# A change to a kernel

A Trainium2 kernel in raw Bass. Each change is traced through the code before it is run; then its result is given, and at the end why.

## The inputs

The reference program's inputs, by name, type and shape:

~~~text
x: float32 [1250, 1024]
src: int32 [20000]
dst: int32 [20000]
L0_gnn_W: float32 [4, 1024, 256]
L0_gnn_a_l: float32 [4, 256]
L0_gnn_a_r: float32 [4, 256]
L0_ffn_rail_maker: float32 [4, 64, 16, 16]
L0_ffn_rail_up_proj: float32 [4, 64, 64, 16]
L0_ffn_w_cproj: float32 [1024, 16384]
L1_gnn_W: float32 [1024, 1024]
L1_gnn_b: float32 [1024]
L1_ffn_w1s: float32 [1024, 256]
L1_ffn_w2s: float32 [1024, 256]
L1_ffn_w3s: float32 [256, 1024]
L1_ffn_W1: float32 [8, 1024, 256]
L1_ffn_W2: float32 [8, 1024, 256]
L1_ffn_W3: float32 [8, 256, 1024]
L1_ffn_Wg: float32 [1024, 8]
~~~

## The kernel

This version passes the check below. Parts that the changes do not touch are left out, as marked.

~~~python
from contextlib import ExitStack
import concourse.bass as bass
from concourse import mybir
F32 = mybir.dt.float32
F32R = mybir.dt.float32r
F16 = mybir.dt.float16
I32 = mybir.dt.int32
U16 = mybir.dt.uint16
ALU = mybir.AluOpType
ACT = mybir.ActivationFunctionType
AX = mybir.AxisListType
NODES = 1250
DIM = 1024
EDGES = 20000
HEADS = 4
P = 125
TILES = NODES // P
# ... lines 18 to 23 left out
BANK = 512
# ... lines 25 to 39 left out
XN_UP = 256.0
# ... lines 41 to 46 left out
PICKS = 16
# ... lines 48 to 54 left out
    def sb(self, name, shape, dt):
        return self.ctx.enter_context(self.nc.sbuf_tensor(f"{self.stage}_{name}", shape, dt))
    def ps(self, name, shape):
        return self.ctx.enter_context(self.nc.psum_tensor(f"{self.stage}_{name}", shape, F32))
    def sem(self, name):
        semaphore = self.nc.alloc_semaphore(f"{self.stage}_{name}")
        self.spent.append(semaphore)
        return semaphore
# ... lines 63 to 74 left out
def opening(nc, ident, room, counts, ct, cnt, deg, indeg, X_all, x, w, a_l, a_r, z_d, el, er, src, dst, maker, up, combs, scales, spare, eps):
    OCTETS = RAILS // 8
    LATE = 6
    X = X_all[0:P]
    with ExitStack() as ctx:
# ... lines 80 to 94 left out
        begin, before = c.sb("begin", [TILES, 1], F32), c.sb("before", [TILES, TILES], F32)
# ... lines 96 to 102 left out
        mean_var, std, rstd = c.sb("mean_var", [P, TILES, 2], F32), c.sb("std", [P, TILES], F32), c.sb("rstd", [P, TILES], F32)
        xn = c.sb("xn", [P, DIM], F32)
# ... lines 105 to 120 left out
        peaks, tops = c.sb("peaks", [128, OCTETS], F32), c.sb("tops", [128, OCTETS + 1], F32)
# ... lines 122 to 144 left out
        stat_set, std_set, rstd_set, xn_set = c.sem("stat_set"), c.sem("std_set"), c.sem("rstd_set"), c.sem("xn_set")
# ... lines 146 to 158 left out
        with nc.Block() as block:
# ... lines 160 to 187 left out
            def _(pool):
# ... lines 189 to 206 left out
                nc.gpsimd.memset(tops[:, OCTETS:OCTETS + 1], TINY).then_inc(tops_set, 1)
                nc.gpsimd.memset(w_tops[:, KT:KT + 1], TINY).then_inc(w_tops_set, 1)
                pool.wait_ge(w_summed, KT)
                nc.gpsimd.partition_all_reduce(w_tops[:, 0:KT], w_sums[:], 128, bass.bass_isa.ReduceOp.max).then_inc(w_tops_set, 1)
                for t in range(TILES):
# ... lines 212 to 215 left out
                    if t == 0:
                        pool.wait_ge(peaks_set, OCTETS)
                        nc.gpsimd.partition_all_reduce(tops[:, 0:OCTETS], peaks[:], 128, bass.bass_isa.ReduceOp.max).then_inc(tops_set, 1)
            @block.vector
            def _(dve):
# ... lines 221 to 242 left out
                nc.vector.tensor_scalar(reach[:], least, begin[:, 0:1], float(P), ALU.subtract, ALU.is_lt).then_inc(step, 1)
# ... lines 244 to 256 left out
                nc.vector.tensor_tensor(span[:], last[:], low[:], ALU.subtract).then_inc(step, 1)
# ... lines 258 to 282 left out
                def normalise(t):
                    if t >= 1:
                        dve.wait_ge(x_turned, t)
                    nc.vector.tensor_scalar(xn[:], X[:, t, :], mean_var[:, t, 0:1], rstd[:, t:t + 1],
                                            ALU.subtract, ALU.mult).then_inc(xn_set, 1)
# ... lines 288 to 302 left out
                def comb_scales():
                    dve.wait_ge(tops_set, 2)
                    nc.vector.tensor_reduce(peak[:], tops[:], AX.X, ALU.max).then_inc(scale_step, 1)
# ... lines 306 to 316 left out
                def comb_lo():
                    dve.wait_ge(hi_set, 1)
                    nc.vector.scalar_tensor_tensor(combs["lo"][:].rearrange("p o h f -> p (o h f)"),
                                                   comb.rearrange("p o f -> p (o f)"), up_scale[:, 0:1].bitcast(F32),
                                                   combs["hi"][:].rearrange("p o h f -> p (o h f)"), ALU.mult,
                                                   ALU.subtract).then_inc(lo_set, 1)
# ... lines 323 to 331 left out
                def w_lo(k):
                    dve.wait_ge(w_hi_set, k + 1)
                    nc.vector.scalar_tensor_tensor(wz_of[k]["lo"], wz[:, k, :], w_up[:, 0:1].bitcast(F32), wz_of[k]["hi"],
                                                   ALU.mult, ALU.subtract).then_inc(w_lo_set, 1)
                def x_lo(n):
                    for h in range(2):
                        dve.wait_ge(xt_hi_set, 2 * n + h + 1)
                        nc.vector.tensor_tensor(xt_of[n % 2]["lo"][:, 4 * h:4 * h + 4, :],
                                                ps_t[:, h, :].rearrange("p (k f) -> p k f", f=128)[:, :, 0:P],
                                                xt_of[n % 2]["hi"][:, 4 * h:4 * h + 4, :], ALU.subtract).then_inc(xt_lo_set, 1)
# ... lines 342 to 397 left out
            def _(pe):
                def turn(t):
                    pe.wait_ge(xn_set, t + 1)
# ... lines 401 to 496 left out
            def _(act):
                def root(n, lo, hi):
                    act.wait_ge(stat_set, 2 * n + 2)
                    nc.scalar.activation(std[:, lo:hi], mean_var[:, lo:hi, 1], ACT.Sqrt, bias=eps_down[:],
                                         scale=XN_UP ** -2).then_inc(std_set, 1)
                def w_sum(k):
                    act.wait_ge(wz_in[k], 16)
                    if k >= 2:
                        act.wait_ge(w_summed, k - 1)
                    nc.scalar.activation(w_junk[k % 2], wz[:, k, :], ACT.Abs, accum_out=w_sums[:, k:k + 1]).then_inc(w_summed, 1)
                def w_hi(k):
                    if k >= 2:
                        act.wait_ge(w_lo_set, k - 1)
                    nc.scalar.activation(wz_of[k]["hi"], wz[:, k, :], ACT.Copy, scale=w_up[:, 0:1].bitcast(F32)).then_inc(w_hi_set, 1)
# ... lines 511 to 517 left out
                def z_copy(t, half):
# ... lines 519 to 522 left out
                    nc.scalar.activation(z[:, half * BANK:(half + 1) * BANK], ps_z[:, half, :], ACT.Copy,
                                         scale=z_down[0:P, 0:1]).then_inc(z_set, 1)
# ... lines 525 to 535 left out
                for b in range(2):
                    up_of = nc.scalar.activation(upb[:, :, b, :], up_c.rearrange("p o (h k) -> p (o h) k", h=HEADS), ACT.Copy,
                                                 scale=side[:, b:b + 1])
                up_of.then_inc(spread_set, 1)
                for r in range(8):
                    mk_of = nc.scalar.activation(mk[:, :, r, :], mk_c.rearrange("p o (h i) -> p (o h) i", h=HEADS), ACT.Copy,
                                                 scale=own[:, r, 0:1])
# ... lines 543 to 545 left out
                for t in range(TILES):
# ... lines 547 to 579 left out
                    if t == 1:
                        act.wait_ge(scale_step, 3)
                        nc.scalar.activation(combs["hi"][:].rearrange("p o h f -> p (o h f)"), comb.rearrange("p o f -> p (o f)"),
                                             ACT.Copy, scale=up_scale[:, 0:1].bitcast(F32)).then_inc(hi_set, 1)
def attention(nc, X, ident, ct, cnt, z_d, el, er, deg, dis, stat_parts, spare, mean_var, std, rstd, rstd_up, eps, ps, rows_d):
    HALF_T = TILES // 2
# ... lines 586 to 590 left out
    with ExitStack() as ctx:
# ... lines 592 to 628 left out
        def maximum(dve, n):
# ... lines 630 to 635 left out
            nc.vector.tensor_tensor_reduce(junk[to], row_a[:, h, :], no_edge[m % 2], 1.0, FAR,
                                           ALU.subtract, ALU.max, max_el[:, t, h:h + 1]).then_inc(maxed, 1)
        def mask(act, m):
            if m >= 2:
                act.wait_ge(maxed, used_masks(m - 2))
            nc.scalar.activation(no_edge[m % 2], cnt[:, m % TILES, :], ACT.Relu, bias=far[:], scale=FAR).then_inc(edgeless, 1)
        def columns_of(dve, lo, hi, done):
# ... lines 643 to 647 left out
            nc.vector.tensor_tensor(col_a[at], er[at], peak[at], ALU.subtract).then_inc(cols_set, 1)
            nc.vector.scalar_tensor_tensor(col_b[at], er[at], SLOPE, peak[at], ALU.mult, ALU.subtract).then_inc(cols_set, 1)
        with nc.Block() as block:
# ... lines 651 to 671 left out
            def _(act):
# ... lines 673 to 677 left out
                nc.scalar.activation(root[:], deg[:], ACT.Sqrt, bias=1.0).then_inc(root_set, 1)
# ... lines 679 to 719 left out
        used, taken, inv_step = c.sem("wt_used"), c.sem("att_taken"), c.sem("inv_step")
        parts_set, layer_set, std_set, rstd_set = c.sem("parts_set"), c.sem("layer_set"), c.sem("std_set"), c.sem("rstd_set")
        xn = [spare[1][0:P, k * DIM:(k + 1) * DIM] for k in range(2)]
        xn_set = c.sem("xn_set")
# ... lines 724 to 728 left out
        with nc.Block() as block:
# ... lines 730 to 754 left out
            def _(dve):
# ... lines 756 to 771 left out
                def take(g):
# ... lines 773 to 786 left out
                    for d in range(HALF_T):
                        b = bank(g, d)
                        to = X[:, half * HALF_T + d, h * HEAD_F:(h + 1) * HEAD_F]
                        nc.vector.scalar_tensor_tensor(to, ps_o[:, b, 0:HEAD_F], inv[:, b:b + 1], to,
                                                       ALU.mult, ALU.add).then_inc(taken, 1)
                def pair_stats(g, d):
                    if d == 0:
                        dve.wait_ge(taken, HALF_T * (g + 1))
# ... lines 795 to 824 left out
                nc.vector.tensor_scalar(rstd_up[:, 0:HALF_T], rstd[:, 0:HALF_T], XN_UP, None, ALU.mult).then_inc(rstd_set, 1)
                dve.wait_ge(rstd_set, 2)
                for t in range(2):
                    nc.vector.tensor_scalar(xn[t], X[:, t, :], mean_var[:, t, 0:1], rstd_up[:, t:t + 1],
                                            ALU.subtract, ALU.mult).then_inc(xn_set, 1)
                dve.wait_ge(xn_set, 2)
            @block.scalar
            def _(act):
                for m in range(STEPS + 1):
                    if m < STEPS:
# ... lines 835 to 839 left out
                        nc.scalar.activation(low(m), row_b[:, h, half * HALF:(half + 1) * HALF], ACT.Identity,
                                             bias=el_low[:, s, h:h + 1]).then_inc(low_set, 1)
# ... lines 842 to 856 left out
                nc.scalar.activation(std[:, 0:HALF_T], mean_var[:, 0:HALF_T, 1], ACT.Sqrt, bias=eps[:]).then_inc(std_set, 1)
            @block.tensor
            def _(pe):
                pe.wait_ge(ones_set, 1)
                for m, (h, half, s) in enumerate(body):
# ... lines 862 to 868 left out
                    if m == LATE_LINES:
                        pe.wait_ge(cols_set, 12)
                        pe.wait_ge(taken, 4 * HALF_T)
# ... lines 872 to 879 left out
                    for d in range(HALF_T):
                        n = g * HALF_T + d
                        if s == 0 and n >= BANKS:
                            pe.wait_ge(taken, n - BANKS + 1)
# ... lines 884 to 886 left out
def rails(nc, X, mean_var, rstd, rstd_up, ident, combs, scales, cproj, stat_parts, w_land, row, next_scales, w_next, bias, std, eps, rooms, xt_d, ps):
    W = 2 * P
    K4 = HEADS
    OCTETS = RAILS // 8
    HALF_T = TILES // 2
# ... lines 892 to 895 left out
    SOURCE_A = ("a11", "a11", "a21", "a11", "a22", "a11", "a12")
    SOURCE_W = ("b11", "b22", "b12", "b11", "b11", "b22", "b21")
    SCALE = (0, 1, 1, 1, 2, 1, 2)
    BLOCK = {"a11": (0, 0), "a12": (1, 0), "a21": (0, 1), "a22": (1, 1)}
    AT = {"b11": (0, 0), "b12": (0, 1), "b21": (1, 0), "b22": (1, 1)}
    HIDDEN = {1: "a12", 4: "a21", 5: "a11", 6: "a22"}
    PARTS = ((0, 0, 2), (2, 4, 5), (0, 2, 4))
    TOP = {"b12": 0, "b11": 1, "b22": 2, "b21": 3}
    END = UNITS - 1
    END_A = ("a21", "a22", "a21", "a22", "a11", "a12", "a11", "a12")
    END_W = ("b12", "b11", "b22", "b21", "b22", "b21", "b12", "b11")
    END_AT = {"b12": (0, 1), "b11": (1, 1), "b22": (0, 0), "b21": (1, 0)}
# ... lines 908 to 910 left out
    with ExitStack() as ctx:
# ... lines 912 to 916 left out
        hid = [{n: c.sb(f"hid_{n}{k}", [128, HEADS, WN], F16) for n in ("hi", "lo")} for k in range(2)]
        acc = c.sb("acc", [128, 3, HALF_T, BANK], F32)
        acc1, acc6, acc7 = [acc[0:P, k] for k in range(3)]
        w = [{n: rooms[k][:, i * 1024:(i + 1) * 1024].bitcast(F16).rearrange("p (k d) -> p k d", k=K4)
              for i, n in enumerate(("hi", "lo"))} for k in range(2)]
        flat = [w_land[k][:].rearrange("p k d -> p (k d)") for k in range(2)]
        b_of = {n: flat[i // 2][:, (i % 2) * 2048:(i % 2 + 1) * 2048].rearrange("p (k d) -> p k d", k=K4)
                for i, n in enumerate(("b11", "b12", "b22", "b21"))}
        lent = acc[:].rearrange("p a t d -> p (a t d)")
        xn = [rooms[1][0:P, k * DIM:(k + 1) * DIM] for k in range(2)] + [lent[0:P, 0:DIM]]
        stage = [{n: lent[:, 2 * DIM + (2 * k + i) * 500:2 * DIM + (2 * k + i + 1) * 500].bitcast(F16)
                  .rearrange("p (o f) -> p o f", o=OCTETS) for i, n in enumerate(("hi", "lo"))} for k in range(STAGES)]
        sums, tops = c.sb("sums", [128, 4], F32), c.sb("tops", [128, 4], F32)
        bound, two = c.sb("bound", [128, 3], F32), c.sb("two", [128, 3], I32)
        w_scale, out_scale = c.sb("w_scale", [128, 3], I32), c.sb("out_scale", [128, 3], F32)
# ... lines 932 to 937 stand in the diff
        stored = [c.sem(f"xt_stored{k}") for k in range(STAGES)]
        blank, summed, top_set, step, scale_set = [c.sem(n) for n in ("acc_blank", "w_summed", "w_top_set", "scale_step", "scale_set")]
        gelu_set = {n: c.sem(f"{n}_set") for n in BLOCK}
        h_sum, s_set, t_set = c.sem("h_sum"), c.sem("s_set"), c.sem("t_set")
        a_hi_set, a_lo_set, w_hi_set, w_lo_set = [c.sem(n) for n in ("a_hi_set", "a_lo_set", "w_hi_set", "w_lo_set")]
        acc_sum, acc_used, joined = c.sem("acc_sum"), c.sem("acc_used"), c.sem("joined")
        parts_set, layer_set, std_set, new_rstd = c.sem("parts_set"), c.sem("layer_set"), c.sem("std_set"), c.sem("new_rstd")
# ... lines 945 to 947 left out
        next_part = {n: w_land[k][:].rearrange("p k d -> p (k d)").bitcast(F16).rearrange("p (k d) -> p k d", k=KT)
                     for k, n in enumerate(("hi", "lo"))}
# ... lines 950 to 967 left out
        def quarter_of(half, cols):
            return X[:, half * HALF_T:(half + 1) * HALF_T, cols * BANK:(cols + 1) * BANK]
# ... lines 970 to 976 left out
        with nc.Block() as block:
            @block.sync
            def _(sp):
# ... lines 980 to 1007 left out
                for name in ("b11", "b12", "b22", "b21"):
# ... lines 1009 to 1022 left out
                sp.dma_start(row[:], bias.partition_broadcast(128)).then_inc(row_in, 16)
                def body(u, left):
# ... lines 1025 to 1031 left out
                    w_load("b22", u)
                    sp.wait_ge(w_lo_set, 7 * u + 3)
                    w_load("b12", u + 1, at)
# ... lines 1035 to 1043 left out
                    w_load("b11", u + 1, at)
                    sp.wait_ge(w_lo_set, 7 * u + 6)
                    w_load("b22", u + 1, at)
                    sp.wait_ge(w_lo_set, 7 * u + 7)
                    w_load("b21", u + 1, at)
                for u in range(END):
                    body(u, END - u)
                sp.wait_ge(a_lo_set, 14 * END + 4)
                next_load(4, 6)
                sp.wait_ge(a_lo_set, 14 * END + 6)
                next_load(6, KT)
            @block.gpsimd
            def _(pool):
                def spread_top(name, u):
                    pool.wait_ge(summed, 4 * u + TOP[name] + 1)
# ... lines 1059 to 1066 stand in the diff
                nc.gpsimd.memset(acc[:], 0.0).then_inc(blank, 1)
                def body(u, b, left):
                    spread_top("b21", u)
                    for name in ("b12", "b11", "b22"):
                        spread_top(name, u + 1)
                over_units(pool, body)
                spread_top("b21", END)
                pool.wait_ge(next_blank, 1)
                nc.gpsimd.memset(next_tops[:, KT + 1:KT + 2], TINY).then_inc(next_tops_set, 1)
                pool.wait_ge(next_peaks_set, KT + 1)
                nc.gpsimd.partition_all_reduce(next_tops[:, 0:KT + 1], next_peaks[:], 128, bass.bass_isa.ReduceOp.max)\
                    .then_inc(next_tops_set, 1)
            @block.scalar
            def _(act):
                def x_hi(t):
                    act.wait_ge(xt_turned, t + 1)
                    if t >= STAGES:
                        act.wait_ge(stored[t % STAGES], 32)
                    nc.scalar.copy(by_four(stage[t % STAGES]["hi"]), turned(t)).then_inc(xt_hi_set, 1)
                def w_sum(name, u, spent, free):
                    act.wait_ge(w_in[name], 32 * u + 16 if name == "b22" else 16 * u + 16)
# ... lines 1088 to 1095 stand in the diff
                    bank, lo, hi = PARTS[j]
                    act.wait_ge(h_sum, before + j + 1)
                    if j == 0 and room is not None:
                        act.wait_ge(a_lo_set, room)
                    if j == 0 and junk_of is not None:
                        act.wait_ge(summed, junk_of)
                    if hi - lo == 2:
                        source = ps[:, 5 + bank:7 + bank, 0:2 * W].rearrange("p a (h f) -> p a h f", h=2)
# ... lines 1104 to 1107 left out
                    nc.scalar.activation(to, source, ACT.Gelu, scale=scales["gelu"][:, 0:1]).then_inc(gelu_set[name], 1)
                def a_hi(u, q, b, piece):
# ... lines 1110 to 1116 left out
                    nc.scalar.activation(hid[(q + b) % 2]["hi"][:, :, PIECES[piece]], raw[SOURCE_A[q]][:, :, PIECES[piece]], ACT.Copy,
                                         scale=scales["hidden"][:, 0:1]).then_inc(a_hi_set, 1)
                def w_hi(u, q, b):
# ... lines 1120 to 1122 left out
                    elif q == 5:
                        act.wait_ge(w_in["b22"], 32 * u + 32)
# ... lines 1125 to 1130 left out
                    nc.scalar.activation(w[(q + b) % 2]["hi"], b_of[SOURCE_W[q]], ACT.Copy,
                                         scale=w_scale[:, k:k + 1].bitcast(F32)).then_inc(w_hi_set, 1)
                def end_a_hi(p):
                    n, turn = 7 * END + p, 7 * END + A_TURN[p]
                    for piece in range(2):
# ... lines 1136 to 1138 left out
                        nc.scalar.activation(hid[(p + 1) % 2]["hi"][:, :, PIECES[piece]], raw[END_A[p]][:, :, PIECES[piece]],
                                             ACT.Copy, scale=scales["hidden"][:, 0:1]).then_inc(a_hi_set, 1)
                def end_w_hi(p):
                    n, k = 7 * END + p, END_SCALE[p]
                    act.wait_ge(w_in[END_W[p]], 32 * END + 16 if END_W[p] == "b22" else 16 * END + 16)
                    act.wait_ge(scale_set, 3 * END + k + 1)
                    act.wait_ge(acc_sum, 5 * n + 5)
                    act.sem_inc(act_tick, 1)
                    nc.scalar.activation(w[(p + 1) % 2]["hi"], b_of[END_W[p]], ACT.Copy,
                                         scale=w_scale[:, k:k + 1].bitcast(F32)).then_inc(w_hi_set, 1)
                def next_hi(lo, hi):
                    act.wait_ge(next_scale_set, 1)
                    act.wait_ge(w_lo_set, 7 * END + 6)
# ... lines 1152 to 1170 stand in the diff
                x_hi(TILES - 1)
# ... lines 1172 to 1177 stand in the diff
                def body(u, b, left):
                    for q in range(7):
                        if q < 6:
                            a_hi(u, q + 1, b, 0)
                            a_hi(u, q + 1, b, 1)
                            if isinstance(u, int) and u == 0 and q == 0:
                                for j in range(3):
                                    gelu("a22", j, 6, None, None)
                            else:
                                w_hi(u, q + 1, b)
                        elif left > 1:
# ... lines 1189 to 1194 left out
                        if q == 0:
                            w_sum("b21", u, "a12", 14 * u + 2)
                        if q == 1:
                            for j in range(3):
                                gelu("a12", j, 12 * u + 9, 14 * u + 2, 4 * u + 4)
                        if q == 2:
                            w_sum("b12", u + 1, "a21", 14 * u + 8)
                        if q == 4:
                            for j in range(3):
                                gelu("a21", j, 12 * u + 12, 14 * u + 8, 4 * u + 5)
                            w_sum("b11", u + 1, "a22", 14 * u + 12)
                        if q == 5:
                            for j in range(3):
                                gelu("a11", j, 12 * u + 15, 14 * u + 14, None)
                            w_sum("b22", u + 1, "a22", 14 * u + 12)
# ... lines 1210 to 1215 left out
                w_sum("b21", END, "a12", 14 * END + 2)
                end_w_hi(2)
                for j in range(3):
                    gelu("a12", j, 12 * END + 9, 14 * END + 2, 4 * END + 4)
# ... lines 1220 to 1226 left out
                nc.scalar.activation(std[:, HALF_T:TILES], mean_var[:, HALF_T:TILES, 1], ACT.Sqrt, bias=eps[:]).then_inc(std_set, 1)
            @block.vector
            def _(dve):
# ... lines 1230 to 1232 left out
                def attention_out():
                    sums = ps[0:P, 3:8, :]
                    nc.vector.tensor_scalar(total[:], sums[:, :, HEAD_F], 1e-30, None, ALU.max).then_inc(inv_step, 1)
# ... lines 1236 to 1238 left out
                    for d in range(HALF_T):
                        to = X[:, HALF_T + d, (HEADS - 1) * HEAD_F:HEADS * HEAD_F]
                        nc.vector.scalar_tensor_tensor(to, sums[:, d, 0:HEAD_F], inv[:, d:d + 1], to, ALU.mult, ALU.add).then_inc(taken, 1)
                def late_stats():
                    dve.wait_ge(taken, HALF_T)
                    for t in range(HALF_T, TILES):
                        nc.vector.bn_stats(stat_parts[:, t, 1, :], X[:, t, BANK:2 * BANK]).then_inc(late_parts, 1)
                def late_layer_of():
                    dve.wait_ge(late_parts, HALF_T)
                    for t in range(HALF_T, TILES):
                        ag = nc.vector.bn_aggr(mean_var[:, t, :], stat_parts[:, t, :, :])
                    ag.then_inc(late_layer, 1)
                def late_rstd_of():
                    dve.wait_ge(late_std, 1)
                    nc.vector.reciprocal(rstd[:, HALF_T:TILES], std[:, HALF_T:TILES]).then_inc(late_rstd, 1)
# ... lines 1254 to 1259 stand in the diff
                    nc.vector.tensor_scalar(xn[t % 3], X[:, t, :], mean_var[:, t, 0:1], rstd_up[:, t:t + 1],
                                            ALU.subtract, ALU.mult).then_inc(xn_set, 1)
                def x_lo(t):
                    dve.wait_ge(xt_hi_set, t + 1)
# ... lines 1264 to 1270 stand in the diff
                        nc.vector.scalar_tensor_tensor(bound[:, 1:2], tops[:, 0:1], bound[:, 0:1], tops[:, 2:3], ALU.add,
                                                       ALU.add).then_inc(step, 1)
                    else:
                        nc.vector.tensor_tensor(bound[:, 2:3], bound[:, 1:2], tops[:, 3:4], ALU.add).then_inc(step, 1)
                    dve.wait_ge(step, 6 * u + 2 * k + 1)
                    nc.vector.tensor_scalar(two[:, k:k + 1], bound[:, k:k + 1].bitcast(I32), EXPONENT, None, ALU.bitwise_and)\
                        .then_inc(step, 1)
# ... lines 1278 to 1281 left out
                def end_scale_of(k):
                    dve.wait_ge(top_set, 4 * END + (2, 4)[k])
                    nc.vector.scalar_tensor_tensor(bound[:, k:k + 1], tops[:, 2 * k:2 * k + 1], TINY, tops[:, 2 * k + 1:2 * k + 2],
# ... lines 1285 to 1292 left out
                def end_a_lo(p):
                    part, turn = hid[(p + 1) % 2], 7 * END + A_TURN[p]
                    for piece in range(2):
                        dve.wait_ge(a_hi_set, 2 * turn + piece + 1)
                        nc.vector.scalar_tensor_tensor(part["lo"][:, :, PIECES[piece]], raw[END_A[p]][:, :, PIECES[piece]],
                                                       scales["hidden"][:, 0:1], part["hi"][:, :, PIECES[piece]],
                                                       ALU.mult, ALU.subtract).then_inc(a_lo_set, 1)
                def end_w_lo(p):
                    part, k = w[(p + 1) % 2], END_SCALE[p]
                    dve.wait_ge(w_hi_set, 7 * END + W_TURN[p] + 1)
                    nc.vector.scalar_tensor_tensor(part["lo"], b_of[END_W[p]], w_scale[:, k:k + 1].bitcast(F32), part["hi"],
                                                   ALU.mult, ALU.subtract).then_inc(w_lo_set, 1)
# ... lines 1305 to 1315 left out
                def a_lo(u, q, b, piece):
                    n = 7 * u + q
                    dve.wait_ge(a_hi_set, 2 * n + piece + 1)
                    part = hid[(q + b) % 2]
                    nc.vector.scalar_tensor_tensor(part["lo"][:, :, PIECES[piece]], raw[SOURCE_A[q]][:, :, PIECES[piece]],
                                                   scales["hidden"][:, 0:1], part["hi"][:, :, PIECES[piece]],
                                                   ALU.mult, ALU.subtract).then_inc(a_lo_set, 1)
                def w_lo(u, q, b):
# ... lines 1324 to 1326 left out
                    nc.vector.scalar_tensor_tensor(part["lo"], b_of[SOURCE_W[q]], w_scale[:, k:k + 1].bitcast(F32), part["hi"],
                                                   ALU.mult, ALU.subtract).then_inc(w_lo_set, 1)
                def s3(u):
                    dve.wait_ge(gelu_set["a21"], 3 * u + 3)
                    dve.wait_ge(a_lo_set, 14 * u + 4)
                    nc.vector.tensor_tensor(raw["a11"][:], raw["a11"][:], raw["a21"][:], ALU.subtract).then_inc(s_set, 1)
# ... lines 1333 to 1336 left out
                def s2(u):
                    dve.wait_ge(a_lo_set, 14 * u + 6)
                    nc.vector.tensor_tensor(raw["a11"][:], raw["a22"][:], raw["a11"][:], ALU.subtract).then_inc(s_set, 1)
                def s4(u):
                    dve.wait_ge(gelu_set["a12"], 3 * u + 3)
                    dve.wait_ge(a_lo_set, 14 * u + 10)
                    nc.vector.tensor_tensor(raw["a11"][:], raw["a12"][:], raw["a11"][:], ALU.subtract).then_inc(s_set, 1)
                def t3(u):
                    dve.wait_ge(w_in["b12"], 16 * u + 16)
                    dve.wait_ge(w_in["b22"], 32 * u + 16)
                    dve.wait_ge(summed, 4 * u + 3)
                    nc.vector.tensor_tensor(b_of["b22"], b_of["b22"], b_of["b12"], ALU.subtract).then_inc(t_set, 1)
                def t1(u):
                    dve.wait_ge(t_set, 4 * u + 1)
                    nc.vector.tensor_tensor(b_of["b12"], b_of["b12"], b_of["b11"], ALU.subtract).then_inc(t_set, 1)
                def t2(u):
                    dve.wait_ge(w_lo_set, 7 * u + 1)
                    dve.wait_ge(t_set, 4 * u + 2)
                    nc.vector.tensor_tensor(b_of["b11"], b_of["b22"], b_of["b11"], ALU.add).then_inc(t_set, 1)
                def t4(u):
                    dve.wait_ge(w_in["b21"], 16 * u + 16)
                    dve.wait_ge(w_lo_set, 7 * u + 4)
                    nc.vector.tensor_tensor(b_of["b11"], b_of["b21"], b_of["b11"], ALU.subtract).then_inc(t_set, 1)
# ... lines 1360 to 1392 left out
                def next_lo(lo, hi):
                    for k in range(lo, hi):
                        dve.wait_ge(next_hi_set, k + 1)
                        nc.vector.scalar_tensor_tensor(next_part["lo"][:, k, :], next_land[k],
                                                       next_scales["w_up"][:, 0:1].bitcast(F32), next_part["hi"][:, k, :],
                                                       ALU.mult, ALU.subtract).then_inc(next_lo_set, 1)
                def parts_of(t, half):
                    nc.vector.bn_stats(stat_parts[:, t, half, :], X[:, t, half * BANK:(half + 1) * BANK]).then_inc(parts_set, 1)
                def layer_of(lo, hi):
                    for t in range(lo, hi):
                        ag = nc.vector.bn_aggr(mean_var[:, t, :], stat_parts[:, t, :, :])
# ... lines 1404 to 1425 stand in the diff
                scale_of(0, 0)
                x_lo(8)
# ... lines 1428 to 1438 stand in the diff
                def body(u, b, left):
                    for q in range(7):
                        if q < 6:
                            a_lo(u, q + 1, b, 0)
                            a_lo(u, q + 1, b, 1)
                        elif left > 1:
                            a_lo(u + 1, 0, 1 - b, 0)
                            a_lo(u + 1, 0, 1 - b, 1)
# ... lines 1447 to 1449 left out
                        if isinstance(u, int) and u == 0 and q == 0:
                            pass
                        elif q < 6:
                            w_lo(u, q + 1, b)
                        elif left > 1:
# ... lines 1455 to 1487 left out
                join(quarter_of(0, 1), quarter_of(1, 1), 0)
                end_scale_of(1)
                join(acc6, acc1, 0)
                join(quarter_of(0, 0), acc1, 0)
                join(acc7, acc6, 2)
                end_w_lo(2)
                join(quarter_of(1, 1), acc7, 4)
# ... lines 1495 to 1497 left out
                join(quarter_of(1, 0), acc7, 4)
                end_w_lo(3)
                join(quarter_of(0, 1), acc6, 2)
# ... lines 1501 to 1530 left out
                    parts_of(t, 1)
                end_take(7, 4, 5)
                dve.wait_ge(next_lo_set, KT)
                dve.wait_ge(new_rstd, 1)
                dve.wait_ge(acc_used, 21 * END + 15)
                parts_of(4, 1)
                dve.wait_ge(parts_set, 2 * TILES)
            @block.tensor
# ... lines 1539 to 1546 stand in the diff
                        pe.wait_ge(xt_lo_set, t - 3)
                    if t >= 6:
                        pe.wait_ge(xt_lo_set, t - 1)
                    for k in range(KT):
                        mm = nc.tensor.transpose(ps[:, turn_bank(t) + k // 4, (k % 4) * P:(k % 4 + 1) * P],
                                                 xn[t % 3][:, k * 128:(k + 1) * 128], ident[0:P, 0:P])
                    mm.then_inc(xt_turned, 1)
                def hidden(name, j, before, turns):
# ... lines 1555 to 1559 left out
                    elif before is not None:
# ... lines 1561 to 1567 left out
                def project(u, q, b, t):
# ... lines 1569 to 1576 left out
                    for k in range(K4):
                        for i, (l, r) in enumerate(SPLIT):
# ... lines 1579 to 1603 left out
                def body(u, b, left):
                    for q in range(7):
                        for t in range(HALF_T):
                            project(u, q, b, t)
                            if isinstance(u, int) and u == 0 and q == 0:
# ... lines 1609 to 1612 left out
                            if q == 1:
                                hidden("a12", j, ("a22", 3 * u), 3 * u)
                            if q == 4:
                                if j == 0:
                                    pe.wait_ge(xs_in[0], 128 * u + 192)
                                hidden("a21", j, ("a12", 3 * u), 3 * u + 3)
# ... lines 1619 to 1624 left out
                def end_project(p, t):
# ... lines 1626 to 1632 left out
                    for k in range(K4):
                        for i, (l, r) in enumerate(SPLIT):
# ... lines 1635 to 1644 left out
def graph_layer(nc, X, mean_var, rstd, ident, w_land, w_part, row, scales, counts, dis, indeg, combs, stat_parts, std, eps,
# ... lines 1646 to 1650 left out
    HALF_T = TILES // 2
    ORDER = list(range(HALF_T, TILES)) + list(range(HALF_T))
    with ExitStack() as ctx:
        c = Core(nc, ctx, "graph")
        xn = [c.sb(f"xn{k}", [P, DIM], F32) for k in range(2)]
        xt = [{n: c.sb(f"xt_{n}{k}", [128, KT, P], F16) for n in ("hi", "lo")} for k in range(2)]
# ... lines 1657 to 1672 left out
        rstd_up = c.sb("rstd_up", [P, TILES], F32)
        h = {n: c.sb(f"h_{n}", [P, TILES, DIM], F16) for n in ("hi", "lo")}
# ... lines 1675 to 1699 left out
        xn_set, turned, xt_hi_set, xt_lo_set = c.sem("xn_set"), c.sem("xt_turned"), c.sem("xt_hi_set"), c.sem("xt_lo_set")
# ... lines 1701 to 1713 left out
        summed, added = c.sem("summed"), c.sem("added")
# ... lines 1715 to 1719 left out
        with nc.Block() as block:
# ... lines 1721 to 1753 left out
            def _(pool):
# ... lines 1755 to 1763 left out
                def part_top(i):
                    pool.wait_ge(part_summed, i + 1)
                    nc.gpsimd.partition_all_reduce(part_tops[:, i:i + 1], part_sums[:, i:i + 1], 128,
                                                   bass.bass_isa.ReduceOp.max).then_inc(part_topped, 1)
# ... lines 1768 to 1775 left out
                for i in range(2, PARTS):
                    if i == OWN_AT:
                        pool.wait_ge(own_peaks_set, 4)
                        nc.gpsimd.partition_all_reduce(own_tops[:], own_peaks[:], 128, bass.bass_isa.ReduceOp.max).then_inc(own_tops_set, 1)
                    part_top(i)
            @block.scalar
            def _(act):
# ... lines 1783 to 1789 left out
                def part_hi(i):
                    act.wait_ge(part_up_set, i + 1)
                    nc.scalar.activation(high[i % HIGHS][:], land[i % LANDS], ACT.Copy,
                                         scale=part_up[:, i:i + 1].bitcast(F32)).then_inc(part_hi_set, 1)
# ... lines 1794 to 1802 left out
                def own_hi():
# ... lines 1804 to 1807 left out
                    for i, n in enumerate(SHARED):
                        nc.scalar.activation(own[n]["hi"], shared[n], ACT.Copy, scale=own_up[:, i:i + 1].bitcast(F32)).then_inc(own_hi_set, 1)
# ... lines 1810 to 1816 left out
                def count_hi(j):
                    act.wait_ge(own_set, j + 2)
                    if j >= RING:
                        act.wait_ge(summed, 2 * (j - RING) + 2)
# ... lines 1821 to 1829 left out
                nc.scalar.activation(std[:, 0:HALF_T], mean_var[:, 0:HALF_T, 1], ACT.Sqrt, bias=eps[:]).then_inc(late_std, 1)
                for t in range(TILES):
                    if t + 1 < TILES:
                        x_hi(t + 1)
                    for half in range(2):
# ... lines 1835 to 1838 left out
                        nc.scalar.activation(h["hi"][:, ORDER[t], cols], mixed[:, half, :], ACT.Copy,
                                             scale=h_scale[:, ORDER[t]:ORDER[t] + 1]).then_inc(h_hi_set, 1)
# ... lines 1841 to 1854 left out
                nc.scalar.activation(std[:, 0:TILES - 1], mean_var[:, 0:TILES - 1, 1], ACT.Sqrt, bias=eps[:]).then_inc(std_set, 1)
            @block.vector
            def _(dve):
                def normalise(t):
                    if t >= 2:
                        dve.wait_ge(turned, t - 1)
                    at = ORDER[t]
                    nc.vector.tensor_scalar(xn[t % 2][:], X[:, at, :], mean_var[:, at, 0:1], rstd_up[:, at:at + 1],
                                            ALU.subtract, ALU.mult).then_inc(xn_set, 1)
                def x_lo(t):
                    dve.wait_ge(xt_hi_set, t + 1)
                    for a in range(2):
                        sub = nc.vector.tensor_tensor(xt[t % 2]["lo"][:, 4 * a:4 * a + 4, :], ps_x[a][:, :, 0:P],
                                                      xt[t % 2]["hi"][:, 4 * a:4 * a + 4, :], ALU.subtract)
                    sub.then_inc(xt_lo_set, 1)
# ... lines 1870 to 1892 left out
                def large_rows():
                    dve.wait_ge(large_sum, 1)
                    sums = ps_z[2][0:PICKS, BANK:BANK + 1]
                    nc.vector.tensor_scalar(nobody[:], sums, 0.0, float(2 * NODES), ALU.is_equal, ALU.mult).then_inc(flag_set, 1)
                    dve.wait_ge(flag_set, 5)
                    nc.vector.scalar_tensor_tensor(large_f[:], sums, -1.0, nobody[:], ALU.add, ALU.add).then_inc(flag_set, 1)
# ... lines 1899 to 1905 left out
                def big_low():
                    dve.wait_ge(big_hi_set, 1)
                    nc.vector.tensor_tensor(big_lo[:], big[:], big_hi[:], ALU.subtract).then_inc(big_lo_set, 1)
# ... lines 1909 to 1937 left out
                def part_lo(i):
                    dve.wait_ge(part_hi_set, i + 1)
                    dve.wait_ge(part_up_set, i + 1)
                    nc.vector.scalar_tensor_tensor(low_of[i % LANDS], land[i % LANDS], part_up[:, i:i + 1].bitcast(F32), high[i % HIGHS][:],
                                                   ALU.mult, ALU.subtract).then_inc(part_lo_set, 1)
# ... lines 1943 to 1948 left out
                def own_lo(i):
                    n = SHARED[i]
                    dve.wait_ge(own_hi_set, i + 1)
                    nc.vector.scalar_tensor_tensor(own[n]["lo"], shared[n], own_up[:, i:i + 1].bitcast(F32), own[n]["hi"],
                                                   ALU.mult, ALU.subtract).then_inc(own_lo_set, 1)
                nc.vector.tensor_scalar(rstd_up[:, HALF_T:TILES], rstd[:, HALF_T:TILES], XN_UP, None, ALU.mult).then_inc(rstd_set, 1)
# ... lines 1955 to 1966 left out
                nc.vector.tensor_scalar(rstd_up[:, 0:HALF_T], rstd[:, 0:HALF_T], XN_UP, None, ALU.mult).then_inc(rstd_set, 1)
# ... lines 1968 to 1974 left out
                for t in range(TILES):
# ... lines 1976 to 1980 left out
                    for half in range(2):
# ... lines 1982 to 1989 left out
                        nc.vector.scalar_tensor_tensor(h["lo"][:, at, cols], mixed[:, half, :], h_scale[:, at:at + 1],
                                                       h["hi"][:, at, cols], ALU.mult, ALU.subtract).then_inc(h_lo_set, 1)
# ... lines 1992 to 2002 left out
                for j in range(TILES):
# ... lines 2004 to 2006 left out
                    for half in range(2):
                        cols = slice(half * BANK, (half + 1) * BANK)
                        part_scales(2 * (TILES + j) + half)
                        dve.wait_ge(summed, 2 * j + half + 1)
# ... lines 2011 to 2014 left out
                    if j < TILES - 1:
                        row_stats(nc, stat_parts, X, j).then_inc(parts_set, 1)
                        dve.wait_ge(parts_set, j + 1)
                        nc.vector.bn_aggr(mean_var[:, j, :], stat_parts[:, j, :, :]).then_inc(layer_set, 1)
# ... lines 2019 to 2035 left out
            def _(pe):
                def turn(t):
                    pe.wait_ge(xn_set, t + 1)
# ... lines 2039 to 2089 left out
                def add_low(j, half):
                    pe.wait_ge(h_pick_set, half + 1)
                    nc.tensor.matmul(ps_z[(TILES + j) % 3][:, half * BANK:(half + 1) * BANK], big_lo[:, j * P:(j + 1) * P],
                                     h_pick[:, half, :], start=False, stop=True).then_inc(summed, 1)
# ... lines 2094 to 2108 left out
def experts(nc, X_all, mean_var, rstd, std, eps, stat_parts, ident, own_w1g, own_w2, own_w3, up_room, w3_room, own_scales, split_two, split_d, W3, xn_d, out):
# ... lines 2110 to 2112 left out
    XN = 4
    XG = 3
    X = X_all[0:P]
    with ExitStack() as ctx:
# ... lines 2117 to 2120 left out
        xn = [xn_room[0:P, k, :] for k in range(XN)]
# ... lines 2122 to 2140 left out
        own_gt = {n: c.sb(f"own_gt_{n}", [128, TILES, 2, P], F16) for n in ("hi", "lo")}
# ... lines 2142 to 2183 left out
        xn_set, xn_stored = c.sem("xn_set"), [c.sem(f"xn_stored{k}") for k in range(XN)]
# ... lines 2185 to 2199 left out
        with nc.Block() as block:
            @block.sync
            def _(sp):
# ... lines 2203 to 2234 left out
                for t in range(TILES):
                    sp.wait_ge(xn_set, t + 1)
# ... lines 2237 to 2292 left out
            def _(act):
                def x_copy(u):
                    n = P if u < TILES else SLOT
                    for h in range(2):
# ... lines 2297 to 2300 left out
                        nc.scalar.activation(to[:, 4 * h:4 * h + 4, :], ps_t[h][:, :, 0:n], ACT.Copy, scale=XN_UP).then_inc(xt_set, 1)
                def gelu(u):
# ... lines 2303 to 2306 left out
                    if u < TILES:
                        nc.scalar.activation(gelu_f[u % 2][0:P, :], ps_a[u % 2][0:P, 0:INTER], ACT.Gelu,
                                             scale=own_scales["gelu"][0:P, 0:1]).then_inc(gelu_set, 1)
                    else:
                        s = u - TILES
                        act.wait_ge(scales_set, 1 if s < EXPERTS else 2)
                        nc.scalar.activation(gelu_f[u % 2][:], ps_a[u % 2][:, 0:INTER], ACT.Gelu,
                                             scale=slot_scale["gelu"][:, s:s + 1]).then_inc(gelu_set, 1)
# ... lines 2315 to 2327 left out
                nc.scalar.activation(std[:, TILES - 1:TILES], mean_var[:, TILES - 1:TILES, 1], ACT.Sqrt, bias=eps[:]).then_inc(last_std, 1)
# ... lines 2329 to 2349 left out
            def _(dve):
# ... lines 2351 to 2357 left out
                def normalise(t):
                    if t >= XN:
                        dve.wait_ge(turned, 2 * (t - XN) + 2)
                        dve.wait_ge(xn_stored[t % XN], 32 * (t // XN))
                    nc.vector.tensor_scalar(xn[t % XN][:], X[:, t, :], mean_var[:, t, 0:1], rstd[:, t:t + 1],
                                            ALU.subtract, ALU.mult).then_inc(xn_set, 1)
# ... lines 2364 to 2377 left out
                def x_lo(u):
                    for h in range(2):
                        dve.wait_ge(xt_set, 2 * u + h + 1)
                        m, part = (P, own_xt[u % 2]) if u < TILES else (SLOT, slot_xt[u % 2])
                        nc.vector.scalar_tensor_tensor(part["lo"][:, 4 * h:4 * h + 4, :], ps_t[h][:, :, 0:m], XN_UP,
                                                       part["hi"][:, 4 * h:4 * h + 4, :], ALU.mult, ALU.subtract).then_inc(xt_lo_set, 1)
                def g_lo(u):
                    dve.wait_ge(gt_set, u + 1)
                    nc.vector.tensor_tensor(own_gt["lo"][:, u], ps_g[u % 2][:, :, 0:P], own_gt["hi"][:, u],
                                            ALU.subtract).then_inc(gt_lo_set, 1)
# ... lines 2388 to 2627 left out
def program(nc, out, x, src, dst, W0, a_l, a_r, maker, up, cproj, W1g, b1g, w1s, w2s, w3s, W1, W2, W3, Wg):
# ... lines 2629 to 2637 left out
    with ExitStack() as ctx:
        keep = Core(nc, ctx, "keep")
        X_all = keep.sb("X", [128, TILES, DIM], F32)
        X = X_all[0:P]
        ident = keep.sb("ident", [128, 128], F32)
        mean_var, rstd = keep.sb("mean_var", [P, TILES, 2], F32), keep.sb("rstd", [P, TILES], F32)
# ... lines 2644 to 2647 left out
        rstd_up = keep.sb("rstd_up", [P, TILES], F32)
# ... lines 2649 to 2666 left out
        combs = {"hi": comb_hi, "lo": c.sb("comb_lo", [128, RAILS // 8, HEADS, 128], F16)}
# ... lines 2668 to 2718 left out
~~~

## The check

Each version is built for the chip and then run in the instruction-level simulator with its race detector on. The run must end, and the outputs must be finite and agree with the reference within bounds. A version can fail by a data race, a semaphore race, a deadlock, NaN or inf, wrong values, a read of memory that it has not written, or a refusal by the build. The simulator fills memory that was never written with NaN and refuses most reads of bytes that still belong to an earlier tile. The race detector takes semaphore waits and drains, with what follows from them, as order. Queue order serves between TensorE's matmuls and transposes, except in the row-tile case below; on another engine it does not order a compute instruction's write after an earlier compute instruction's read, whatever the distance. It also counts as data races, when nothing orders them, two engines on one PSUM bank and 32-partition quadrant, reads included; two matmuls from different row tiles of one tiling mode into one bank and quadrant; and two Pool instructions in which different Q7 cores both read or both write the same 16 partitions, the cores being counted from each operand's start partition. A wait on an engine's compute instruction covers its earlier compute instructions. Most reads of SBUF or PSUM bytes last written under another tensor's name are refused, padding included.

## Change 1, to the kernel above

~~~diff
--- before.py
+++ after.py
@@ -932,6 +932,8 @@
         warm, warm_set = c.sb("warm", [128, 1], F32), c.sem("warm_set")
         inv_step, taken, late_parts = c.sem("inv_step"), c.sem("att_taken"), c.sem("late_parts")
         late_layer, late_std, late_rstd = c.sem("late_layer"), c.sem("late_std"), c.sem("late_rstd")
+        NORM_ACT = (4, 6, 8)
+        shift, shift_set, xn_act_set = c.sb("shift", [P, TILES], F32), c.sem("shift_set"), c.sem("xn_act_set")
         xn_set, xt_turned, xt_hi_set, xt_lo_set = [c.sem(n) for n in ("xn_set", "xt_turned", "xt_hi_set", "xt_lo_set")]
         xs_in, w_in = [c.sem(f"xs_in{k}") for k in range(2)], {n: c.sem(f"{n}_in") for n in AT}
         first_in = c.sem("first_in")
@@ -1059,8 +1061,12 @@
                     pool.sem_inc(pool_tick, 1)
                     nc.gpsimd.partition_all_reduce(tops[:, TOP[name]:TOP[name] + 1], sums[:, TOP[name]:TOP[name] + 1], 128,
                                                    bass.bass_isa.ReduceOp.max).then_inc(top_set, 1)
-                for name in ("b12", "b11", "b22"):
-                    spread_top(name, 0)
+                def first_top(name, n):
+                    pool.wait_ge(summed, n)
+                    nc.gpsimd.partition_all_reduce(tops[:, TOP[name]:TOP[name] + 1], sums[:, TOP[name]:TOP[name] + 1], 128,
+                                                   bass.bass_isa.ReduceOp.max).then_inc(top_set, 1)
+                for n, name in enumerate(("b11", "b12", "b22")):
+                    first_top(name, n + 1)
                 for k in range(STAGES):
                     pool.wait_ge(stored[k], 32 * TILES // STAGES)
                 pool.wait_ge(xt_turned, TILES)
@@ -1088,8 +1094,10 @@
                     if free is not None:
                         act.wait_ge(a_lo_set, free)
                     k = TOP[name]
-                    if not isinstance(u, int) or 4 * u + k >= 1:
+                    if not isinstance(u, int) or u >= 1 or name == "b21":
                         act.wait_ge(summed, 4 * u + k)
+                    elif name != "b11":
+                        act.wait_ge(summed, 1 if name == "b12" else 2)
                     junk = raw[spent][:].rearrange("p h f -> p (h f)")[:, 0:K4 * BANK].rearrange("p (k d) -> p k d", k=K4)
                     nc.scalar.activation(junk, b_of[name], ACT.Abs, accum_out=sums[:, k:k + 1]).then_inc(summed, 1)
                 def gelu(name, j, before, room, junk_of):
@@ -1152,19 +1160,26 @@
                     for k in range(lo, hi):
                         nc.scalar.activation(next_part["hi"][:, k, :], next_land[k], ACT.Copy,
                                              scale=next_scales["w_up"][:, 0:1].bitcast(F32)).then_inc(next_hi_set, 1)
+                def normalise(t):
+                    act.wait_ge(xt_turned, t - 2)
+                    act.wait_ge(shift_set, 1 if t < HALF_T else 2)
+                    nc.scalar.activation(xn[t % 3], X[:, t, :], ACT.Identity, bias=shift[:, t:t + 1],
+                                         scale=rstd_up[:, t:t + 1]).then_inc(xn_act_set, 1)
                 for t in range(TILES - 1):
                     x_hi(t)
-                    if t == 4:
+                    if t == 1:
+                        act.wait_ge(taken, HALF_T)
+                    if t + 3 in NORM_ACT:
+                        normalise(t + 3)
+                    if t == 2:
+                        w_sum("b11", 0, "a12", None)
+                    if t == 3:
                         act.wait_ge(late_layer, 1)
                         nc.scalar.activation(std[:, HALF_T:TILES], mean_var[:, HALF_T:TILES, 1], ACT.Sqrt, bias=eps[:]).then_inc(late_std, 1)
                         act.wait_ge(warm_set, 1)
                         nc.scalar.activation(warm[:], warm[:], ACT.Gelu)
-                    if t == 3:
+                    if t == 6:
                         w_sum("b12", 0, "a12", None)
-                    if t == 5:
-                        w_sum("b11", 0, "a12", None)
-                    if t == 7:
-                        w_sum("b22", 0, "a12", None)
                 w_hi(0, 0, 0)
                 gelu("a11", 0, 0, None, None)
                 gelu("a11", 1, 0, None, None)
@@ -1172,6 +1187,7 @@
                 a_hi(0, 0, 0, 0)
                 gelu("a11", 2, 0, None, None)
                 a_hi(0, 0, 0, 1)
+                w_sum("b22", 0, "a12", None)
                 w_hi(0, 1, 0)
                 for j in range(3):
                     gelu("a21", j, 3, None, None)
@@ -1254,6 +1270,9 @@
                     dve.wait_ge(late_rstd, 1)
                     nc.vector.tensor_scalar(rstd_up[:, HALF_T:TILES], rstd[:, HALF_T:TILES], XN_UP, None, ALU.mult).then_inc(late_rstd, 1)
                     dve.wait_ge(late_rstd, 2)
+                def shift_of(lo, hi):
+                    nc.vector.scalar_tensor_tensor(shift[:, lo:hi], mean_var[:, lo:hi, 0], -1.0, rstd_up[:, lo:hi], ALU.mult,
+                                                   ALU.mult).then_inc(shift_set, 1)
                 def normalise(t):
                     if t >= 3:
                         dve.wait_ge(xt_turned, t - 2)
@@ -1264,7 +1283,7 @@
                     nc.vector.tensor_tensor(by_four(stage[t % STAGES]["lo"]), turned(t), by_four(stage[t % STAGES]["hi"]),
                                             ALU.subtract).then_inc(xt_lo_set, 1)
                 def scale_of(k, u):
-                    dve.wait_ge(top_set, 4 * u + k + 2)
+                    dve.wait_ge(top_set, 1 if k == 0 and isinstance(u, int) and u == 0 else 4 * u + k + 2)
                     if k == 0:
                         nc.vector.tensor_scalar(bound[:, 0:1], tops[:, 1:2], TINY, None, ALU.add).then_inc(step, 1)
                     elif k == 1:
@@ -1404,22 +1423,21 @@
                     ag.then_inc(layer_set, 1)
                 nc.vector.memset(next_peaks[:], 0.0).then_inc(next_blank, 1)
                 attention_out()
+                shift_of(0, HALF_T)
                 normalise(2)
                 x_lo(0)
                 normalise(3)
+                late_stats()
                 x_lo(1)
-                late_stats()
-                normalise(4)
+                late_layer_of()
                 x_lo(2)
-                late_layer_of()
-                x_lo(3)
                 late_rstd_of()
                 normalise(5)
-                normalise(6)
+                shift_of(HALF_T, TILES)
+                x_lo(3)
                 x_lo(4)
                 normalise(7)
                 x_lo(5)
-                normalise(8)
                 x_lo(6)
                 normalise(9)
                 x_lo(7)
@@ -1428,11 +1446,12 @@
                 w_lo(0, 0, 0)
                 x_lo(TILES - 1)
                 a_lo(0, 0, 0, 0)
+                a_lo(0, 0, 0, 1)
+                dve.wait_ge(xn_set, 5)
+                dve.wait_ge(xn_act_set, len(NORM_ACT))
+                nc.vector.tensor_tensor(quarter_of(0, 1), quarter_of(0, 1), quarter_of(1, 1), ALU.subtract)
                 t3(0)
-                a_lo(0, 0, 0, 1)
                 scale_of(1, 0)
-                dve.wait_ge(xn_set, TILES - 2)
-                nc.vector.tensor_tensor(quarter_of(0, 1), quarter_of(0, 1), quarter_of(1, 1), ALU.subtract)
                 w_lo(0, 1, 0)
                 s3(0)
                 dve.wait_ge(blank, 1)
@@ -1539,8 +1558,10 @@
             def _(pe):
                 pe.sem_inc(acc_sum, 10)
                 def turn(t):
-                    if t >= 2:
-                        pe.wait_ge(xn_set, t - 1)
+                    if t in NORM_ACT:
+                        pe.wait_ge(xn_act_set, NORM_ACT.index(t) + 1)
+                    elif t >= 2:
+                        pe.wait_ge(xn_set, t - 1 - sum(a < t for a in NORM_ACT))
                     if t == 1:
                         pe.wait_ge(taken, HALF_T)
                     if 4 <= t <= 5:
~~~

### Trace

1. The diff, hunk by hunk.
 - Hunk 1: `NORM_ACT = (4, 6, 8)`, a tile `shift` [125, 10] F32, and semaphores `shift_set`, `xn_act_set`.
 - Hunk 2 (Pool): `first_top` replaces three `spread_top` calls, in order b11, b12, b22 at `summed` 1, 2, 3, without `pool_tick`.
 - Hunk 3 (ACT): the `summed` waits in `w_sum` for u = 0.
 - Hunk 4 (ACT): a new `normalise(t)` writing `xn[t % 3]`, and a reordered loop: b11 at t = 2, Sqrt at t = 3, b12 at t = 6, `normalise(t + 3)` for 4, 6, 8.
 - Hunk 5 (ACT): `w_sum("b22", 0, ...)` moved after `a_hi(0, 0, 0, 1)`.
 - Hunk 6 (DVE): `shift_of`.
 - Hunk 7 (DVE): `scale_of(0, 0)` waits for `top_set` 1.
 - Hunk 8 (DVE): the order of the normalise, `x_lo` and late statistics calls.
 - Hunk 9 (DVE): the X quarter subtraction and `t3(0)` trade places with `a_lo`.
 - Hunk 10 (PE): `turn(t)` waits on `xn_act_set` for 4, 6, 8, otherwise on a reduced `xn_set`.

2. Hunks 2, 3 and 7: do the counts of `summed` and `top_set` name the right tops? ACT issues b11, b12, b22. The wait for b11 is none, for b12 `summed >= 1`, for b22 `summed >= 2`, and for b21 `4 * 0 + 3 = 3`. Pool then reduces b11 at 1, b12 at 2, b22 at 3, so `top_set` 1 means column 1. `scale_of(0, 0)` reads only `tops[:, 1:2]`, so 1 is enough. `scale_of(1, 0)` waits for 3 and reads columns 0 and 2, both ready. The junk writes to `raw["a12"]` are chained by the same waits.

3. Hunk 2: `pool_tick` loses three increments. The printed lines show no wait on `pool_tick`; if one exists it is in left-out lines, so no verdict rests on it.

4. Hunks 1 and 6: is `shift` written before it is read, and legally? `shift_of` is a `scalar_tensor_tensor` with inputs [125, 5] from `mean_var` and `rstd_up`, scalar -1.0, all in SBUF from partition 0. The result is -mean * rstd_up, so Identity with `scale=rstd_up` and this bias gives (x - mean) * rstd_up. The algebra matches the DVE form. The first call covers columns 0 to 4, the second 5 to 9. ACT waits `shift_set` 1 for t < 5 and 2 otherwise. The bytes are guarded.

5. Hunk 10: the PE counts. The DVE normalises tiles 2, 3, 5, 7, 9, giving `xn_set` 1 to 5. `turn(2)` waits for 1, `turn(3)` for 2, `turn(5)` for 5 - 1 - 1 = 3, `turn(7)` for 7 - 1 - 2 = 4, `turn(9)` for 9 - 1 - 3 = 5. Tiles 4, 6, 8 wait for `xn_act_set` 1, 2, 3. The counts match.

6. Hunk 4, slot reuse. Tile 4 uses slot 1 (after tile 1), tile 6 slot 0 (after 3), tile 8 slot 2 (after 5). `act.wait_ge(xt_turned, t - 2)` gives 2, 4, 6, meaning turns 1, 3, 5 are done, exactly the previous readers. In the other direction `normalise(7)` on the DVE waits `xt_turned` 5, so turn 4 has read ACT's bytes. No race there.

7. Hunk 4, progress on ACT. The queue is run by hand.
 - t = 0: `x_hi(0)`; 3 is not in `NORM_ACT`.
 - t = 1: `x_hi(1)`, `taken >= 5`, then `normalise(4)`: `xt_turned >= 2`, `shift_set >= 1`. The first `shift_of` follows `attention_out()` on the DVE with no wait on ACT's later work, so this proceeds.
 - t = 2: `x_hi(2)`, 5 not in the tuple, `w_sum("b11", ...)`.
 - t = 3: `x_hi(3)`; 3 + 3 = 6 is in the tuple, so `normalise(6)` comes next. It waits `xt_turned >= 4` and, as 6 is not below `HALF_T` = 5, `shift_set >= 2`. Only after it in program order stands `if t == 3:` with `act.wait_ge(late_layer, 1)` and the Sqrt that does `.then_inc(late_std, 1)`.

8. Can `shift_set` reach 2 before that Sqrt? The DVE order is `shift_of(0, HALF_T)`, `normalise(2)`, `x_lo(0)`, `normalise(3)`, `late_stats()`, `x_lo(1)`, `late_layer_of()`, `x_lo(2)`, `late_rstd_of()`, `normalise(5)`, `shift_of(HALF_T, TILES)`. `late_rstd_of` begins with `dve.wait_ge(late_std, 1)`. The semaphore is new in this stage (`c.sem("late_std")`), and its only printed increment in `rails` is the ACT Sqrt. So the DVE stops in `late_rstd_of` with `shift_set` at 1, and ACT stops in `normalise(6)` needing 2.

9. Could another path break the cycle? `shift_set` is created by this diff, so no unchanged left-out line can increment it, and the diff calls `shift_of` exactly twice. The Trainium skill's PSUM page says the ScalarE queue is strict FIFO, so the Sqrt cannot pass the instruction held before it; a sequencer wait holds it likewise. In the old text the Sqrt at t = 4 stood behind nothing that needed the late rstd. The cycle is ACT `normalise(6)` → DVE `shift_of(5, 10)` → DVE `late_rstd_of` → ACT Sqrt → ACT `normalise(6)`. It closes on every schedule.

10. Remaining places, briefly. Hunk 5: `t3(0)` waits `summed >= 3`, now met after `a_hi(0, 0, 0, 1)`; both `a_lo(0, 0, 0, *)` calls precede `t3`, and nothing printed before `w_sum("b22")` on ACT needs `t3`. Hunk 9: the in-place write of `X[:, 0:5, 512:1024]` waits for `xn_set` 5 and `xn_act_set` 3, so ACT's read of tile 4 is covered. Pool's memset of `acc` follows `xt_turned` 10, which covers `xn[2]`. None of these is reached once ACT and the DVE have stopped.

11. Weighing. The slot, count and algebra checks close. The placement of `normalise(t + 3)` ahead of the t = 3 Sqrt does not: tile 6 needs a shift derived from a standard deviation that the same queue computes afterwards. It does not depend on timing, and no data race is seen among the printed accesses up to that point. The forecast is that ACT and the DVE wait on each other early in the `rails` stage and the run stops in a deadlock.

Verdict before the run: it deadlocks (chance of passing: 3 in 100).

### Result

The version deadlocked.

~~~text
DeadlockException: Deadlock detected!
simulate(): machine quiescent with 14 timeline(s) still parked — deadlock:
  Core 0: DVE waits for ACT, ACT waits for DVE.
  The program has branches, so an instruction said to be still to come may never run.
  Core 0: DVE is stuck at I-7743 (Reciprocal, kernel.py:1269): rails_late_std (Sem105) is 0 and must be >= 1. ACT I-6599 (Activation, kernel.py:1178) would add 1, but comes 1 instruction after I-6597, where ACT is stuck.
  Core 0: ACT is stuck at I-6597 (Activation, ker
~~~

## Trying a fix

Steps 7 to 9 found it: DVE's Reciprocal (line 1269) needs `rails_late_std` 1 from ACT's I-6599 (line 1178), behind I-6597. The text on I-6597 is cut; it fits the printed `normalise(6)`. The Sqrt must precede that call within `t == 3`.

~~~diff
--- before.py
+++ after.py
@@ -1170,6 +1170,4 @@
                     if t == 1:
                         act.wait_ge(taken, HALF_T)
-                    if t + 3 in NORM_ACT:
-                        normalise(t + 3)
                     if t == 2:
                         w_sum("b11", 0, "a12", None)
@@ -1179,4 +1177,6 @@
                         act.wait_ge(warm_set, 1)
                         nc.scalar.activation(warm[:], warm[:], ACT.Gelu)
+                    if t + 3 in NORM_ACT:
+                        normalise(t + 3)
                     if t == 6:
                         w_sum("b12", 0, "a12", None)
~~~

The Sqrt now needs only `late_layer`, which the DVE reaches after `x_lo(1)`, whose copy ACT issued earlier. `late_std` then releases the second `shift_of` and `normalise(6)`. Tiles 4 and 8 keep their places, and no count changes. The later turns also advance when the printed waits are followed by hand. The remaining risk is a hidden fault after this point, chiefly around the moved `w_sum("b22")`, the X subtraction or the dropped `pool_tick` increments. Chance of passing: 83 in 100.

The patched version passed the check.

The pass confirms the patch, which cures the fault: the full change stands and no wait is added or dropped. `normalise(6)` now follows the Sqrt and the warm-up Gelu, but it could not have finished its wait before the Sqrt anyway. "The Sqrt now needs only `late_layer`" is false: `x_hi(3)` precedes it with `act.wait_ge(xt_turned, t + 1)`. That wait does not need the late rstd, since `turn(3)` waits for `xn_set` 2, which `normalise(3)` on the DVE gives before `late_rstd_of()`. The patched version was not run on a chip.

## Why change 1 failed

The deciding rule comes from the code: on an in-order queue, a wait must not stand before the instruction that it depends on through another engine. Before the change, `normalise(6)` ran on DVE after `late_rstd_of()`, and nothing ahead of the Sqrt on ACT needed the late rstd. The Trainium skill lists unsatisfiable semaphore waits as a cause of hangs, so a chip would hang too (not run).

The trace in hindsight. The verdict was right, and by the real cause; steps 7 to 9 decided it and hold. One detail of step 1 is false, without effect on the verdict: in hunk 9 only `t3(0)` trades places with `a_lo(0, 0, 0, 1)`. The X quarter subtraction stood after both `a_lo` calls before and still does; it moves ahead of `t3(0)` and `scale_of(1, 0)`.

Step 3 left `pool_tick` open. The patched version keeps `first_top`, so the pass shows no fault from the three lost increments under the check. The other reorderings of step 10 likewise passed with it, though none was run alone.

To carry over. When work or its wait moves to another place or another queue, walk every queue on the path with real loop indices and see that no instruction stands behind a wait that depends on that instruction's own completion.
